# A change to a kernel

A Trainium2 kernel in Tile for eight cores. Each change is traced through the code before it is run; then its result is given, and at the end why.

## The inputs

From the reference program:

~~~python
kernel_name = 'mk_audio_tower_d1_tok_audfeat512_r4_236433'
~~~

The reference program's inputs, by name, type and shape, before any split over the cores:

~~~text
x: bfloat16 [16, 64, 750]
L0_tok_w1: bfloat16 [202, 808]
L0_tok_b1: bfloat16 [808]
L0_tok_w2: bfloat16 [808, 128]
L0_tok_b2: bfloat16 [128]
L0_attn_W_qkv: bfloat16 [128, 1536]
L0_attn_W_out: bfloat16 [512, 128]
L0_attn_b_out: bfloat16 [128]
L0_ffn_Wr: bfloat16 [128, 8]
L0_ffn_W1: bfloat16 [8, 128, 512]
L0_ffn_b1: bfloat16 [8, 512]
L0_ffn_W2: bfloat16 [8, 512, 128]
L0_ffn_b2: bfloat16 [8, 128]
~~~

## The kernel

This version passes the check below.

~~~python
import math
import numpy as np
import concourse.bass as bass
from concourse import mybir
from concourse.kernels.custom_comms.mesh import tile_mesh_allgather_device
F32 = mybir.dt.float32
F16 = mybir.dt.float16
BF = mybir.dt.bfloat16
ALU = mybir.AluOpType
AF = mybir.ActivationFunctionType
AX = mybir.AxisListType.X
GROUPS = [list(range(8))]
TINY = 1e-9
KWAYS = 16
ROUNDS = 5
WARM = 4
def input_shard_spec():
    return {"x": (("core_a", "core_b", "hbm"), None, None)}
def _dft_table():
    n = np.arange(200)[:, None]
    k = np.arange(101)[None, :]
    ang = 2.0 * np.pi * ((n * k) % 200) / 200.0
    c, s = np.cos(ang), -np.sin(ang)
    s[:, 0] = 0.0
    s[:, 100] = 0.0
    full = np.stack([c, s], axis=1)
    hi = full.astype(np.float16)
    lo = (full - hi.astype(np.float64)).astype(np.float16)
    t = np.stack([hi, lo], axis=1).reshape(2, 100, 2, 2, 101)
    return np.ascontiguousarray(t.transpose(1, 0, 2, 3, 4))
def kernel(tc, ins, outs):
    nc = tc.nc
    out = outs[0]
    dft_d = nc.inline_tensor(_dft_table(), name="dft_const")
    id_d = nc.inline_tensor(np.eye(128, dtype=np.float32), name="ident_const")
    sel = np.zeros((128, 4, 128), np.float16)
    for p in range(128):
        m = (p % 64) // 2
        if m < 4:
            sel[p, m, :] = -1.0
    sel_d = nc.inline_tensor(sel, name="sel_const")
    small = np.zeros((128, 64), np.float32)
    small[:, 0] = np.arange(128) % 16 + 1
    small[:, 8:24] = np.arange(128)[:, None] % 16 == np.arange(16)[None, :]
    small[:, 24] = -0.5
    small[:, 25] = TINY
    small[:, 26] = math.e
    small[:, 27] = 0.5
    small_d = nc.inline_tensor(small, name="small_const")
    ij = np.add.outer(np.arange(9), np.arange(9)).astype(np.float32)
    ij[0, 0] = 1e-30
    rec_d = nc.inline_tensor(np.tile((1.0 / ij).reshape(1, 81), (128, 1)).astype(np.float32), name="rec_const")
    with (
        tc.sbuf_pool(name="const", bufs=1) as cst,
        tc.sbuf_pool(name="work", bufs=2) as wk,
        tc.sbuf_pool(name="one", bufs=1) as one,
        tc.psum_pool(name="ps", bufs=1) as pp,
    ):
        def ps2(shape, dtype=F32):
            return pp.tile(shape, dtype, name="pwide", tag="pwide", bufs=2)
        def psr(shape, dtype=F32):
            return pp.tile(shape, dtype, name="prow", tag="prow", bufs=2)
        def ps1(shape, dtype=F32):
            return pp.tile(shape, dtype, name="pnarrow", tag="pnarrow", bufs=2)
        nc.scalar.preload_act_table_set("natural_log_exp_and_others")
        xt = one.tile([128, 800], BF, name="xt")
        nc.sync.dma_start(out=xt[:, 0:750], in_=ins["x"][:].rearrange("b c f -> (b c) f"))
        idf = cst.tile([128, 128], F32, name="idf")
        nc.scalar.dma_start(out=idf[:], in_=id_d[:, :])
        dft = cst.tile([100, 2, 2, 2, 101], F16, name="dft")
        nc.scalar.dma_start(out=dft[:], in_=dft_d[:])
        w1t = cst.tile([102, 2, 808], BF, name="w1t")
        w1 = ins["L0_tok_w1"]
        nc.sync.dma_start(out=w1t[0:101, 0, :], in_=w1[0:101, :])
        nc.sync.dma_start(out=w1t[0:101, 1, :], in_=w1[101:202, :])
        nc.sync.dma_start(out=w1t[101:102, 0, :], in_=ins["L0_tok_b1"][:].unsqueeze(0))
        w2t = cst.tile([102, 8, 128], BF, name="w2t")
        nc.sync.dma_start(out=w2t[0:101, :, :], in_=ins["L0_tok_w2"][:].rearrange("(m p) d -> p m d", p=101))
        nc.sync.dma_start(out=w2t[101:102, 0, :], in_=ins["L0_tok_b2"][:].unsqueeze(0))
        wqkv = cst.tile([128, 1536], BF, name="wqkv")
        nc.sync.dma_start(out=wqkv[:], in_=ins["L0_attn_W_qkv"][:, :])
        wo = cst.tile([128, 4, 128], BF, name="wo")
        nc.sync.dma_start(out=wo[:], in_=ins["L0_attn_W_out"][:].rearrange("(m p) d -> p m d", p=128))
        small = cst.tile([128, 64], F32, name="small")
        nc.sync.dma_start(out=small[:], in_=small_d[:, :])
        rec = cst.tile([128, 81], F32, name="rec")
        nc.sync.dma_start(out=rec[:], in_=rec_d[:, :])
        sel = cst.tile([128, 4, 128], F16, name="sel")
        nc.sync.dma_start(out=sel[:], in_=sel_d[:])
        bout = cst.tile([128, 128], BF, name="bout")
        nc.sync.dma_start(out=bout[:], in_=ins["L0_attn_b_out"][:].partition_broadcast(128))
        wr = cst.tile([128, 8], BF, name="wr")
        nc.sync.dma_start(out=wr[:], in_=ins["L0_ffn_Wr"][:, :])
        fw1 = cst.tile([128, 8, 512], BF, name="fw1")
        nc.sync.dma_start(out=fw1[:], in_=ins["L0_ffn_W1"][:].rearrange("e d f -> d e f"))
        fb1 = cst.tile([1, 8, 512], BF, name="fb1")
        nc.sync.dma_start(out=fb1[:], in_=ins["L0_ffn_b1"][:].unsqueeze(0))
        fw2 = cst.tile([128, 8, 4, 128], BF, name="fw2")
        nc.sync.dma_start(out=fw2[:], in_=ins["L0_ffn_W2"][:].rearrange("e (p c) d -> p e c d", c=4))
        fb2 = cst.tile([128, 8, 128], BF, name="fb2")
        nc.sync.dma_start(out=fb2[:], in_=ins["L0_ffn_b2"][:].partition_broadcast(128))
        nc.vector.memset(xt[:, 750:800], 0.0)
        ones_h = cst.tile([128, 128], F16, name="ones_h")
        nc.vector.memset(ones_h[:], 1.0)
        warm_in = cst.tile([128, 512], F16, name="warm_in")
        nc.vector.memset(warm_in[:], 1.0)
        def keep_warm(dst, n):
            for _ in range(n):
                nc.tensor.matmul(dst, ones_h[:], warm_in[:, 0 : dst.shape[1]], start=True, stop=True)
        keep_warm(psr([128, 512])[:], 3)
        idb = cst.tile([128, 128], BF, name="idb")
        nc.vector.tensor_copy(idb[:], idf[:])
        idh = cst.tile([128, 128], F16, name="idh")
        nc.vector.tensor_copy(idh[:], idf[:])
        featA = one.tile([102, 512], F16, name="featA")
        nc.gpsimd.memset(featA[:], 1.0)
        featB = one.tile([101, 512], F16, name="featB")
        h1T = one.tile([102, 8, 512], F16, name="h1T")
        nc.gpsimd.memset(h1T[:, 0, :], 1.0)
        ones_f = cst.tile([128, 128], F32, name="ones_f")
        nc.gpsimd.memset(ones_f[:], 1.0)
        t16 = [one.tile([128, 128], F16, name=f"t16_{u}") for u in range(4)]
        cnd = [one.tile([128, 8, 2, 9], F32, name=f"cnd_{u}") for u in range(4)]
        rst = cst.tile([128, 16, 9], F32, name="rst")
        nc.gpsimd.memset(rst[:], 1.0)
        nc.gpsimd.memset(rst[:, :, 0:1], 0.0)
        for u in range(4):
            nc.gpsimd.memset(t16[u][:], 0.0)
            nc.gpsimd.memset(cnd[u][:, :, 0, 0:1], -1.0)
            nc.gpsimd.memset(cnd[u][:, :, 1, 0:1], 0.0)
        nc.gpsimd.tensor_scalar_mul(w1t[0:101, 1, :], w1t[0:101, 1, :], -4.0)
        pt = ps1([100, 2, 4, 128], BF)
        for s in range(4):
            for kc in range(2):
                nc.tensor.transpose(pt[:, kc, s, :], xt[:, s * 200 + kc * 100 : s * 200 + kc * 100 + 100], idb[:])
        xT = one.tile([100, 2, 2, 2, 64, 2], BF, name="xT")
        for b in range(2):
            for sh in range(2):
                src = pt[:, :, 2 * sh : 2 * sh + 2, b * 64 : (b + 1) * 64]
                dst = xT[:, :, b, :, :, sh]
                if sh == 0:
                    nc.vector.tensor_copy(dst, src)
                else:
                    nc.scalar.copy(dst, src)
        def ln_stats(src):
            st = wk.tile([128, 6], F32, name="st", tag="st", bufs=3)
            mv = wk.tile([128, 2], F32, name="mv", tag="mv", bufs=3)
            nc.vector.bn_stats(st[:], src)
            nc.vector.bn_aggr(mv[:], st[:])
            rs = wk.tile([128, 1], F32, name="rs", tag="rs", bufs=3)
            nc.gpsimd.tensor_scalar_add(rs[:], mv[:, 1:2], 1e-5)
            nc.gpsimd.tensor_tensor(rs[:], rs[:], small[:, 24:25], ALU.pow)
            return src, mv, rs
        def ln_apply(ln, dstT, shift=0.0):
            src, mv, rs = ln
            xn = wk.tile([128, 128], F16, name="xn", tag="xn", bufs=3)
            nc.vector.tensor_scalar(xn[:], src, mv[:, 0:1], rs[:], ALU.subtract, ALU.mult)
            pq = ps1([128, 128], F16)
            nc.tensor.transpose(pq[:], xn[:], idh[:])
            if shift:
                nc.scalar.activation(dstT, pq[:], AF.Identity, bias=ones_f[:, 0:1])
            else:
                nc.scalar.copy(dstT, pq[:])
        def layernorm(src, dstT):
            ln_apply(ln_stats(src), dstT)
        hres = [one.tile([128, 2, 128], F32, name=f"hres{b}") for b in range(2)]
        xnT = one.tile([128, 512], F16, name="xnT")
        x2T = one.tile([128, 512], F16, name="x2T")
        pdft = []
        for b in range(2):
            pd = ps1([101, 2, 256])
            rhs = xT[:, :, b].rearrange("p k a c d -> p k (a c d)")
            for ri in range(2):
                for i in range(4):
                    kc, hl = i // 2, i % 2
                    nc.tensor.matmul(pd[:, ri, :], dft[:, kc, hl, ri, :], rhs[:, kc, :], start=(i == 0), stop=(i == 3))
            pdft.append(pd)
        keep_warm(psr([128, 512])[:], 7)
        keep_warm(psr([128, 512])[:], 7)
        pw = ps1([128, 4, 128], BF)
        for m in range(4):
            nc.tensor.transpose(pw[:, m, :], wqkv[:, 1024 + m * 128 : 1152 + m * 128], idb[:])
        wvT = cst.tile([128, 4, 128], BF, name="wvT")
        nc.vector.tensor_copy(wvT[:], pw[:])
        pv = ps2([128, 2, 4, 128])
        for m in range(4):
            for hf in range(2):
                sl = slice(hf * 64, hf * 64 + 64)
                nc.tensor.matmul(pv[:, hf, m, :], wvT[sl, m, :], wo[sl, m, :], start=True, stop=True)
        wvo = cst.tile([128, 8, 128], F16, name="wvo")
        nc.vector.tensor_copy(wvo[:], pv[:].rearrange("p a m d -> p (a m) d"))
        sqs, rr, tt, qs = [], [], [], []
        for b in range(2):
            cs = slice(b * 256, (b + 1) * 256)
            pd = pdft[b]
            sq = wk.tile([101, 2, 256], F32, name="sq", tag="sq")
            nc.scalar.activation(sq[:], pd[:], AF.Square, bias=small[0:101, 25:26])
            ss = wk.tile([101, 256], F32, name="ss", tag="ss")
            nc.vector.scalar_tensor_tensor(ss[:], sq[:, 0, :], 1e-18, sq[:, 1, :], ALU.max, ALU.add)
            lg = wk.tile([101, 256], F32, name="lg", tag="lg")
            nc.scalar.activation(lg[:], ss[:], AF.Ln)
            r = wk.tile([101, 256], F32, name="r", tag="r")
            nc.scalar.activation(r[:], lg[:], AF.Exp, scale=0.5)
            nc.gpsimd.tensor_copy(featA[0:101, cs], r[:])
            den = wk.tile([101, 256], F32, name="den", tag="den")
            ai = wk.tile([101, 256], F32, name="ai", tag="ai")
            nc.scalar.activation(ai[:], pd[:, 1, :], AF.Abs)
            nc.vector.tensor_tensor(den[:], ai[:], r[:], ALU.add)
            ld = wk.tile([101, 256], F32, name="ld", tag="ld")
            nc.scalar.activation(ld[:], den[:], AF.Ln)
            inv = wk.tile([101, 256], F32, name="inv", tag="inv")
            nc.scalar.activation(inv[:], ld[:], AF.Exp, scale=-1.0)
            t = wk.tile([101, 256], F32, name="t", tag="t")
            nc.vector.scalar_tensor_tensor(t[:], pd[:, 0, :], TINY, inv[:], ALU.add, ALU.mult)
            q = wk.tile([101, 256], F32, name="q", tag="q")
            nc.vector.tensor_scalar(q[:], pd[:, 1, :], 0.0, 0.5, ALU.is_ge, ALU.subtract)
            tt.append(t)
            qs.append(q)
        keep_warm(psr([128, 512])[:], 6)
        keep_warm(psr([128, 512])[:], 6)
        for b in range(2):
            cs = slice(b * 256, (b + 1) * 256)
            at = wk.tile([101, 256], F32, name="at", tag="at")
            nc.scalar.activation(at[:], tt[b][:], AF.Arctan)
            nc.vector.scalar_tensor_tensor(featB[:, cs], at[:], math.pi / 4, qs[b][:], ALU.subtract, ALU.mult)
        for b in range(2):
            cs = slice(b * 256, (b + 1) * 256)
            for mh in range(2):
                ph = ps2([101, 4, 256])
                for mm in range(4):
                    ms = slice((mh * 4 + mm) * 101, (mh * 4 + mm + 1) * 101)
                    nc.tensor.matmul(ph[:, mm, :], w1t[0:102, 0, ms], featA[:, cs], start=True, stop=False)
                    nc.tensor.matmul(ph[:, mm, :], w1t[0:101, 1, ms], featB[:, cs], start=False, stop=True)
                nc.scalar.activation(h1T[0:101, mh * 4 : mh * 4 + 4, cs], ph[:], AF.Gelu)
            p2 = ps1([128, 2, 128])
            for t in range(2):
                ts_ = slice(b * 256 + t * 128, b * 256 + t * 128 + 128)
                for m in range(8):
                    k = 102 if m == 0 else 101
                    nc.tensor.matmul(p2[:, t, :], h1T[0:k, m, ts_], w2t[0:k, m, :], start=(m == 0), stop=(m == 7))
            for t in range(2):
                layernorm(p2[:, t, :], xnT[:, b * 256 + t * 128 : b * 256 + t * 128 + 128])
            nc.vector.tensor_tensor(hres[b][:], p2[:], bout[:].unsqueeze(1).to_broadcast([128, 2, 128]), ALU.add)
        neg = cst.tile([128, 128], BF, name="neg")
        nc.gpsimd.memset(neg[:], -1.0 / 128)
        pos = cst.tile([1, 128], BF, name="pos")
        nc.gpsimd.memset(pos[:], 1.0 / 128)
        w1u = cst.tile([128, 8, 512], F16, name="w1u")
        for e in range(8):
            pu = psr([128, 512])
            nc.tensor.matmul(pu[:], neg[:], fw1[:, e, :], start=True, stop=False)
            nc.tensor.matmul(pu[:], pos[:], fb1[:, e, :], start=False, stop=True)
            nc.vector.tensor_tensor(w1u[:, e, :], fw1[:, e, :], pu[:], ALU.add)
        ways_h = cst.tile([128, KWAYS], F16, name="ways_h")
        nc.vector.tensor_copy(ways_h[:], small[:, 8 : 8 + KWAYS])
        wrr = cst.tile([128, 128], BF, name="wrr")
        nc.vector.tensor_copy(wrr[:].rearrange("p (e k) -> p e k", k=16), wr[:].unsqueeze(2).to_broadcast([128, 8, 16]))
        wsq = cst.tile([128, 128], F32, name="wsq")
        nc.gpsimd.tensor_tensor(wsq[:], wrr[:], wrr[:], ALU.mult)
        pn = ps1([128, 2])
        nc.tensor.matmul(pn[:, 0:1], wsq[:], ones_f[:, 0:1], start=True, stop=True)
        nc.tensor.matmul(pn[:, 1:2], wrr[:], ones_h[:, 0:1], start=True, stop=True)
        bnd = cst.tile([128, 1], F32, name="bnd")
        nc.vector.tensor_scalar(bnd[:], pn[:, 0:1], 128.0 * 1.02, 1e-12, ALU.mult, ALU.add)
        nc.gpsimd.tensor_tensor(bnd[:], bnd[:], small[:, 27:28], ALU.pow)
        lgx = one.tile([128, 514], F32, name="lgx")
        nc.vector.tensor_copy(lgx[:, 512:513], bnd[:])
        nc.vector.tensor_tensor(lgx[:, 513:514], pn[:, 1:2], bnd[:], ALU.subtract)
        qT, kT, vp = {}, {}, {}
        def att_qk(b, k_engine):
            cs = slice(b * 256, (b + 1) * 256)
            qT[b] = wk.tile([128, 4, 256], F16, name="qT", tag="qT")
            kT[b] = wk.tile([128, 4, 256], F16, name="kT", tag="kT")
            pq = ps2([128, 4, 256])
            for m in range(4):
                nc.tensor.matmul(pq[:, m, :], wqkv[:, m * 128 : m * 128 + 128], xnT[:, cs], start=True, stop=True)
            nc.scalar.mul(qT[b][:], pq[:], 0.125)
            pk = ps2([128, 4, 256])
            for m in range(4):
                nc.tensor.matmul(pk[:, m, :], wqkv[:, 512 + m * 128 : 640 + m * 128], xnT[:, cs], start=True, stop=True)
            if k_engine == "v":
                nc.vector.tensor_copy(kT[b][:], pk[:])
            else:
                nc.scalar.copy(kT[b][:], pk[:])
        def att_v(b):
            vp[b] = wk.tile([128, 2, 8, 128], F16, name="vp", tag="vp")
            for t in range(2):
                pv = ps2([128, 8, 128])
                for hh in range(2):
                    nc.tensor.matmul(
                        pv[:, hh * 4 : hh * 4 + 4, :].rearrange("p a d -> p (a d)"),
                        xnT[:, b * 256 + t * 128 : b * 256 + t * 128 + 128],
                        wvo[:, hh * 4 : hh * 4 + 4, :].rearrange("p a d -> p (a d)"),
                        start=True, stop=True,
                    )
                nc.scalar.copy(vp[b][:, t], pv[:])
        class Unit:
            def __init__(self, u):
                self.u, self.b, self.t = u, u // 2, u % 2
                self.c = cnd[u]
                self.pz = {}
            def rows(self, r):
                mp, hf = r // 2, r % 2
                q, k = qT[self.b], kT[self.b]
                sl = slice(hf * 64, hf * 64 + 64)
                pz = psr([128, 2, 256])
                for mm in range(2):
                    m = mp * 2 + mm
                    nc.tensor.matmul(pz[:, mm, :], q[sl, m, self.t * 128 : self.t * 128 + 128], k[sl, m, :], start=True, stop=True)
                self.pz[r] = pz
            def tops(self, r):
                mp, hf = r // 2, r % 2
                for mm in range(2):
                    g = hf * 4 + mp * 2 + mm
                    for a in range(2):
                        nc.vector.max(self.c[:, g, a, 1:9], self.pz[r][:, mm, a * 128 : a * 128 + 128])
            def cands(self):
                cum = wk.tile([128, 8, 2, 9], F32, name="cum", tag="cum")
                nc.vector.tensor_tensor_scan(
                    cum[:].rearrange("p g a i -> p (g a i)"), rst[:].rearrange("p g i -> p (g i)"),
                    self.c[:].rearrange("p g a i -> p (g a i)"), 0.0, ALU.mult, ALU.add)
                self.cb = wk.tile([128, 8, 81], F32, name="cb", tag="cb")
                cb4 = self.cb[:].rearrange("p g (i j) -> p g i j", j=9)
                nc.gpsimd.tensor_tensor(
                    cb4, cum[:, :, 0, :].unsqueeze(3).to_broadcast([128, 8, 9, 9]),
                    cum[:, :, 1, :].unsqueeze(2).to_broadcast([128, 8, 9, 9]), ALU.add)
                nc.gpsimd.tensor_tensor(self.cb[:], self.cb[:], rec[:].unsqueeze(1).to_broadcast([128, 8, 81]), ALU.mult)
            def start(self):
                self.tau = wk.tile([128, 8], F32, name="tau", tag="tau", bufs=4)
                nc.vector.reduce_max(self.tau[:], self.cb[:], AX)
            def tau_rows(self, warm=0):
                view = t16[self.u][:].rearrange("p (h m l) -> p h m l", h=2, l=2)
                tv = self.tau[:].rearrange("p (h m) -> p h m", h=2)
                nc.vector.tensor_copy(view[:, :, 0:4, 0], tv)
                nc.vector.tensor_tensor(view[:, :, 0:4, 1], tv, view[:, :, 0:4, 0], ALU.subtract)
                ptau = ps1([128, 512])
                keep_warm(ptau[:, 128:512], warm)
                nc.tensor.matmul(ptau[:, 0:128], t16[self.u][:], idh[:], start=True, stop=True)
                self.tT = wk.tile([128, 128], F16, name="tT", tag="tT", bufs=4)
                nc.scalar.copy(self.tT[:], ptau[:, 0:128])
            def relu_pass(self, engines):
                q, k = qT[self.b], kT[self.b]
                self.aT = wk.tile([128, 2, 8, 128], F16, name="aT", tag="aT", bufs=4)
                for jt in range(2):
                    pz = ps2([128, 2, 4, 128])
                    for m in range(4):
                        for hf in range(2):
                            sl = slice(hf * 64, hf * 64 + 64)
                            nc.tensor.matmul(pz[:, hf, m, :], sel[sl, m, :], self.tT[sl, :], start=True, stop=False)
                        for hf in range(2):
                            sl = slice(hf * 64, hf * 64 + 64)
                            nc.tensor.matmul(pz[:, hf, m, :], k[sl, m, jt * 128 : jt * 128 + 128], q[sl, m, self.t * 128 : self.t * 128 + 128], start=False, stop=True)
                    src = pz[:].rearrange("p h m i -> p (h m) i")
                    if engines[jt] == "a":
                        nc.scalar.activation(self.aT[:, jt], src, AF.Relu)
                    else:
                        nc.vector.tensor_scalar_max(self.aT[:, jt], src, 0.0)
            def marks(self):
                self.mk = wk.tile([128, 2, 8, 128], F16, name="mk", tag="mk")
                for jt in range(2):
                    nc.vector.tensor_single_scalar(self.mk[:, jt], self.aT[:, jt], 0.0, ALU.is_gt)
            def sums(self):
                self.psk = ps1([128, 2, 8])
                for w, src in ((0, self.aT), (1, self.mk)):
                    for g in range(8):
                        for jt in range(2):
                            nc.tensor.matmul(self.psk[:, w, g : g + 1], src[:, jt, g, :], ones_h[:, 0:1], start=(jt == 0), stop=(jt == 1))
            def newton(self):
                rk = wk.tile([128, 8], F32, name="rk", tag="rk")
                nc.vector.tensor_scalar_max(rk[:], self.psk[:, 1, :], 1.0)
                nc.vector.reciprocal(rk[:], rk[:])
                dl = wk.tile([128, 8], F32, name="dl", tag="dl")
                nc.vector.scalar_tensor_tensor(dl[:], self.psk[:, 0, :], -1.0, rk[:], ALU.add, ALU.mult)
                tau2 = wk.tile([128, 8], F32, name="tau", tag="tau", bufs=4)
                nc.vector.tensor_tensor(tau2[:], self.tau[:], dl[:], ALU.add)
                self.tau = tau2
            def values(self):
                self.po = ps1([128, 128])
                n = 0
                for jt in range(2):
                    for g in range(8):
                        nc.tensor.matmul(self.po[:], self.aT[:, jt, g, :], vp[self.b][:, jt, g, :], start=(n == 0), stop=(n == 15))
                        n += 1
            def norm(self):
                h = hres[self.b][:, self.t, :]
                nc.vector.tensor_tensor(h, self.po[:], h, ALU.add)
                self.ln = ln_stats(h)
            def finish(self):
                ln_apply(self.ln, x2T[:, self.u * 128 : self.u * 128 + 128], 1.0)
        un = [Unit(u) for u in range(4)]
        ysb = one.tile([128, 8, 4, 128], BF, name="ysb")
        fw1v = w1u[:].rearrange("d e (p c) -> d e p c", c=4)
        g1s = {}
        def ffn_up(b, e):
            g1 = wk.tile([128, 4, 256], BF, name="g1", tag="g1", bufs=4)
            pf = ps2([128, 4, 256])
            for fc in range(4):
                nc.tensor.matmul(pf[:, fc, :], fw1v[:, e, :, fc], x2T[:, b * 256 : b * 256 + 256], start=True, stop=True)
            nc.scalar.activation(g1[:], pf[:], AF.Gelu)
            g1s[b, e] = g1
        def ffn_down(b, e):
            g1 = g1s[b, e]
            py = psr([128, 2, 128])
            for t in range(2):
                for fc in range(4):
                    nc.tensor.matmul(py[:, t, :], g1[:, fc, t * 128 : t * 128 + 128], fw2[:, e, fc, :], start=(fc == 0), stop=(fc == 3))
            nc.vector.tensor_tensor(ysb[:, e, b * 2 : b * 2 + 2], py[:], fb2[:, e, :].unsqueeze(1).to_broadcast([128, 2, 128]), ALU.add)
        def at(u):
            return un[u] if 0 <= u < 4 else None
        with tc.manual_schedule(engines={mybir.EngineType.PE, mybir.EngineType.Activation, mybir.EngineType.DVE}):
            att_qk(0, "v")
            for r in range(2):
                un[0].rows(r)
            un[0].tops(0)
            un[0].rows(2)
            un[0].tops(1)
            un[0].rows(3)
            att_qk(1, "a")
            un[0].tops(2)
            un[1].rows(0)
            un[0].tops(3)
            un[1].rows(1)
            un[0].cands()
            att_v(0)
            un[1].tops(0)
            un[1].rows(2)
            un[1].tops(1)
            un[1].rows(3)
            att_v(1)
            un[1].tops(2)
            un[2].rows(0)
            for w in range(6):
                A, B, G, C, D = at(w), at(w - 1), at(w - 2), at(w + 1), at(w + 2)
                if A:
                    A.start()
                    A.tau_rows(WARM)
                if w == 0:
                    C.tops(3)
                    D.rows(1)
                    C.cands()
                if B:
                    B.sums()
                if A:
                    A.relu_pass("aa")
                if D:
                    D.tops(0)
                    D.rows(2)
                if B:
                    B.newton()
                    B.tau_rows()
                if D:
                    D.tops(1)
                    D.rows(3)
                if G:
                    G.values()
                    G.norm()
                if B:
                    B.relu_pass("aa" if A else "av")
                if A:
                    A.marks()
                if D:
                    D.tops(2)
                    if w < 1:
                        un[3].rows(0)
                if G:
                    G.finish()
                if D:
                    D.tops(3)
                    if w < 1:
                        un[3].rows(1)
                    D.cands()
        plr = ps1([128, 512])
        nc.tensor.matmul(plr[:], wrr[:], x2T[:], start=True, stop=True)
        nc.vector.tensor_copy(lgx[:, 0:512], plr[:])
        ex = one.tile([128, 514], F32, name="ex")
        with tc.collective(replica_groups=GROUPS, shared_outs=[ex[:]], sems=1) as cc:
            (recv,) = cc.sems
            inc = cc.remote_dma_broadcast_einops(ex[:], lgx[:], remote_sem=recv, rearrange="R (S k) t -> S (R k) t", sizes={"k": 16})
            cc.wait_inc(recv, inc, acquire=[ex[:]])
        plt = ps1([128, 4, 8])
        for t in range(4):
            nc.tensor.matmul(plt[:, t, :], x2T[:, t * 128 : t * 128 + 128], wr[:], start=True, stop=True)
        lt = one.tile([128, 4, 8], F32, name="lt")
        nc.vector.tensor_copy(lt[:], plt[:])
        mt = one.tile([128, 8], F32, name="mt")
        nc.vector.reduce_max(mt[:], lt[:].rearrange("p t e -> p e t"), AX)
        pm = ps1([8, 128])
        nc.tensor.transpose(pm[:], mt[:], idf[:])
        mr = one.tile([8, 1], F32, name="mr")
        nc.vector.reduce_max(mr[:], pm[:], AX)
        md = one.tile([8, 8], F32, name="md")
        nc.vector.tensor_scalar_mul(md[:], idf[0:8, 0:8], mr[:, 0:1])
        pmb = ps1([128, 8])
        nc.tensor.matmul(pmb[:], ones_f[0:8, :], md[:], start=True, stop=True)
        ed = one.tile([128, 4, 8], F32, name="ed")
        nc.vector.tensor_tensor(ed[:], lt[:], pmb[:].unsqueeze(1).to_broadcast([128, 4, 8]), ALU.subtract)
        ms = one.tile([1, 16], F32, name="ms")
        nc.vector.tensor_copy(ms[:, 0:8], pmb[0:1, :])
        ep = one.tile([128, 4, 8], F32, name="ep")
        nc.gpsimd.tensor_tensor(ep[:].rearrange("p t e -> p (t e)"), small[:, 26:27].to_broadcast([128, 32]), ed[:].rearrange("p t e -> p (t e)"), ALU.pow)
        srch = {}
        def search_init():
            step = one.tile([128, ROUNDS], F32, name="step")
            for i in range(ROUNDS):
                nc.vector.tensor_scalar_mul(step[:, i : i + 1], ex[:, 512:513] if i == 0 else step[:, i - 1 : i], (2.0 if i == 0 else 1.0) / (KWAYS + 1))
            th = wk.tile([128, 1], F32, name="th", tag="th")
            nc.vector.scalar_tensor_tensor(th[:], small[:, 0:1], step[:, 0:1], ex[:, 513:514], ALU.mult, ALU.add)
            srch.update(step=step, lo=ex[:, 513:514], th=th)
        def search_round(i):
            step, lo = srch["step"], srch["lo"]
            jk = wk.tile([128, 512], F16, name="jk", tag="jk")
            ct = wk.tile([128, 1], F16, name="ct", tag="ct")
            with nc.allow_low_precision("counts up to 512 are exact in fp16"):
                nc.vector.tensor_scalar(jk[:], ex[:, 0:512], srch["th"][:, 0:1], None, ALU.is_ge, ALU.add, accum_out=ct[:])
            if i + 1 < ROUNDS:
                base = wk.tile([128, 1], F32, name="base", tag="base")
                nc.vector.scalar_tensor_tensor(base[:], small[:, 0:1], step[:, i + 1 : i + 2], lo, ALU.mult, ALU.add)
            pc = ps1([128, KWAYS])
            nc.tensor.matmul(pc[:], ct[:, 0:1].to_broadcast([128, 128]), ways_h[:], start=True, stop=True)
            ge = wk.tile([128, KWAYS], F32, name="ge", tag="ge")
            ns = wk.tile([128, 1], F32, name="ns", tag="ns")
            nc.vector.tensor_scalar(ge[:], pc[:], 1023.5, None, ALU.is_ge, ALU.add, accum_out=ns[:])
            if i + 1 < ROUNDS:
                th = wk.tile([128, 1], F32, name="th", tag="th")
                nc.vector.scalar_tensor_tensor(th[:], ns[:], step[:, i : i + 1], base[:], ALU.mult, ALU.add)
                srch["th"] = th
            lo2 = wk.tile([128, 1], F32, name="lo", tag="lo")
            nc.vector.scalar_tensor_tensor(lo2[:], ns[:], step[:, i : i + 1], lo, ALU.mult, ALU.add)
            srch["lo"] = lo2[:]
        msg = one.tile([8, 16], F32, name="msg")
        def share_sums():
            pe_ = ps1([1, 32])
            nc.tensor.matmul(pe_[:], ones_f[:, 0:1], ep[:].rearrange("p t e -> p (t e)"), start=True, stop=True)
            nc.vector.reduce_sum(ms[:, 8:16], pe_[:].rearrange("o (t e) -> o e t", e=8), AX)
            with tc.collective(replica_groups=GROUPS, shared_outs=[msg[:]], sems=1) as cc:
                (recv,) = cc.sems
                inc = cc.remote_dma_broadcast_einops(msg[:], ms[:], remote_sem=recv, repeat="R p c -> S (R p) c")
                cc.wait_inc(recv, inc, acquire=[msg[:]])
        ef = one.tile([128, 4, 8], F32, name="ef")
        def scale_sums():
            pms = ps1([8, 2, 8])
            for i in range(2):
                nc.tensor.transpose(pms[:, i, :], msg[:, i * 8 : i * 8 + 8], idf[0:8, 0:8])
            gm = one.tile([8, 1], F32, name="gm")
            nc.vector.reduce_max(gm[:], pms[:, 0, :], AX)
            d = one.tile([8, 9], F32, name="d")
            nc.vector.tensor_scalar(d[:, 0:8], pms[:, 0, :], gm[:, 0:1], None, ALU.subtract)
            nc.vector.tensor_scalar(d[:, 8:9], mr[:], gm[:, 0:1], None, ALU.subtract)
            pw_ = one.tile([8, 9], F32, name="pw_")
            nc.gpsimd.tensor_tensor(pw_[:], small[0:8, 26:27].to_broadcast([8, 9]), d[:], ALU.pow)
            sp = one.tile([8, 8], F32, name="sp")
            nc.vector.tensor_tensor(sp[:], pms[:, 1, :], pw_[:, 0:8], ALU.mult)
            sm = one.tile([8, 1], F32, name="sm")
            nc.vector.reduce_sum(sm[:], sp[:], AX)
            nc.vector.reciprocal(sm[:], sm[:])
            md2 = one.tile([8, 8], F32, name="md2")
            nc.vector.tensor_scalar(md2[:], idf[0:8, 0:8], sm[:, 0:1], pw_[:, 8:9], ALU.mult, ALU.mult)
            pfb = ps1([128, 8])
            nc.tensor.matmul(pfb[:], ones_f[0:8, :], md2[:], start=True, stop=True)
            nc.vector.tensor_tensor(ef[:], ep[:], pfb[:].unsqueeze(1).to_broadcast([128, 4, 8]), ALU.mult)
        allt = one.tile([1, 8], F32, name="allt")
        def share_threshold():
            with tc.collective(replica_groups=GROUPS, shared_outs=[allt[:]], sems=1) as cc:
                (recv,) = cc.sems
                inc = cc.remote_dma_broadcast_einops(allt[:].rearrange("p (r c) -> p r c", c=1), srch["lo"][0:1, :], remote_sem=recv, repeat="R p c -> S p R c")
                cc.wait_inc(recv, inc, acquire=[allt[:]])
        search_init()
        for i in range(ROUNDS):
            search_round(i)
            if i == 2:
                share_sums()
        share_threshold()
        scale_sums()
        todo = [(0, e) for e in range(8)] + [(1, e) for e in range(8)]
        for n, be in enumerate(todo):
            ffn_up(*be)
            if n:
                ffn_down(*todo[n - 1])
        ffn_down(*todo[-1])
        pbt = ps1([128, 8])
        nc.tensor.matmul(pbt[:], ones_f[0:1, :], allt[:], start=True, stop=True)
        wm = one.tile([128, 4, 8], F32, name="wm")
        nc.vector.tensor_tensor(wm[:], lt[:], pbt[:].unsqueeze(1).to_broadcast([128, 4, 8]), ALU.is_ge)
        wb = one.tile([128, 4, 8], F32, name="wb")
        nc.vector.tensor_tensor(wb[:], wm[:], ef[:], ALU.mult)
        mine = one.tile([128, 4, 128], BF, name="mine")
        ov = out.rearrange("(r b) (p t) d -> p b r (t d)", r=8, b=2, t=2)
        for b in range(2):
            pc2 = ps1([128, 2, 128])
            for t2 in range(2):
                t = b * 2 + t2
                for n, e in enumerate((5, 0, 6, 1, 2, 3, 7, 4)):
                    dg = wk.tile([128, 128], BF, name="dg", tag="dg", bufs=32)
                    if e == 5:
                        nc.gpsimd.tensor_scalar_mul(dg[:], idb[:], wb[:, t, e : e + 1])
                    elif e > 5:
                        nc.scalar.mul(dg[:], idb[:], wb[:, t, e : e + 1])
                    else:
                        nc.vector.tensor_scalar_mul(dg[:], idb[:], wb[:, t, e : e + 1])
                    nc.tensor.matmul(pc2[:, t2, :], dg[:], ysb[:, e, t, :], start=(n == 0), stop=(n == 7))
            nc.vector.tensor_tensor(mine[:, b * 2 : b * 2 + 2, :], pc2[:], hres[b][:], ALU.add)
            every = one.tile([128, 8, 256], BF, name=f"every{b}")
            tile_mesh_allgather_device(tc, every[:], mine[:, b * 2 : b * 2 + 2, :].rearrange("p t d -> p (t d)"), "R p f -> S p R f", replica_groups=GROUPS)
            nc.sync.dma_start(out=ov[:, b, 0:4], in_=every[:, 0:4, :])
            nc.scalar.dma_start(out=ov[:, b, 4:8], in_=every[:, 4:8, :])
~~~

## The check

Each version is built for the chip and then run in the instruction-level simulator with its race detector on. The run must end, and the outputs must be finite and agree with the reference within bounds. A version can fail by a data race, a semaphore race, a deadlock, NaN or inf, wrong values, a read of memory that it has not written, or a refusal by the build. The simulator fills memory that was never written with NaN and refuses most reads of bytes that still belong to an earlier tile. Tile gives a tile its slot at its first write; tiles of one tag take their slots in the order in which the code first writes them, while other ready work may be reordered; a deadlock over slots is found when the kernel is built. The race detector takes semaphore waits and drains, with what follows from them, as order. Queue order serves between TensorE's matmuls and transposes, except in the row-tile case below; on another engine it does not order a compute instruction's write after an earlier compute instruction's read, whatever the distance. It also counts as data races, when nothing orders them, two engines on one PSUM bank and 32-partition quadrant, reads included; two matmuls from different row tiles of one tiling mode into one bank and quadrant; and two Pool instructions in which different Q7 cores both read or both write the same 16 partitions, the cores being counted from each operand's start partition. A wait on an engine's compute instruction covers its earlier compute instructions. Most reads of SBUF or PSUM bytes last written under another tensor's name are refused, padding included.

## Change 1, to the kernel above

~~~diff
--- before.py
+++ after.py
@@ -14,6 +14,8 @@
 KWAYS = 16
 ROUNDS = 5
 WARM = 4
+FAR = 0.25
+PASSES = 8
 def input_shard_spec():
     return {"x": (("core_a", "core_b", "hbm"), None, None)}
 def _dft_table():
@@ -164,6 +166,8 @@
         def layernorm(src, dstT):
             ln_apply(ln_stats(src), dstT)
         hres = [one.tile([128, 2, 128], F32, name=f"hres{b}") for b in range(2)]
+        hatt = [one.tile([128, 2, 128], F32, name=f"hatt{b}") for b in range(2)]
+        far = one.tile([128, 32], F32, name="far")
         xnT = one.tile([128, 512], F16, name="xnT")
         x2T = one.tile([128, 512], F16, name="x2T")
         pdft = []
@@ -365,7 +369,7 @@
                     for g in range(8):
                         for jt in range(2):
                             nc.tensor.matmul(self.psk[:, w, g : g + 1], src[:, jt, g, :], ones_h[:, 0:1], start=(jt == 0), stop=(jt == 1))
-            def newton(self):
+            def newton(self, check=False):
                 rk = wk.tile([128, 8], F32, name="rk", tag="rk")
                 nc.vector.tensor_scalar_max(rk[:], self.psk[:, 1, :], 1.0)
                 nc.vector.reciprocal(rk[:], rk[:])
@@ -374,6 +378,9 @@
                 tau2 = wk.tile([128, 8], F32, name="tau", tag="tau", bufs=4)
                 nc.vector.tensor_tensor(tau2[:], self.tau[:], dl[:], ALU.add)
                 self.tau = tau2
+                if check:
+                    nc.gpsimd.tensor_scalar_mul(rk[:], rk[:], FAR)
+                    nc.gpsimd.tensor_tensor(far[:, self.u * 8 : self.u * 8 + 8], dl[:], rk[:], ALU.subtract)
             def values(self):
                 self.po = ps1([128, 128])
                 n = 0
@@ -382,8 +389,8 @@
                         nc.tensor.matmul(self.po[:], self.aT[:, jt, g, :], vp[self.b][:, jt, g, :], start=(n == 0), stop=(n == 15))
                         n += 1
             def norm(self):
-                h = hres[self.b][:, self.t, :]
-                nc.vector.tensor_tensor(h, self.po[:], h, ALU.add)
+                h = hatt[self.b][:, self.t, :]
+                nc.vector.tensor_tensor(h, self.po[:], hres[self.b][:, self.t, :], ALU.add)
                 self.ln = ln_stats(h)
             def finish(self):
                 ln_apply(self.ln, x2T[:, self.u * 128 : self.u * 128 + 128], 1.0)
@@ -446,7 +453,7 @@
                     D.tops(0)
                     D.rows(2)
                 if B:
-                    B.newton()
+                    B.newton(True)
                     B.tau_rows()
                 if D:
                     D.tops(1)
@@ -469,6 +476,28 @@
                     if w < 1:
                         un[3].rows(1)
                     D.cands()
+        isfar = one.tile([128, 32], F32, name="isfar")
+        nfar = one.tile([128, 1], F32, name="nfar")
+        nc.vector.tensor_scalar(isfar[:], far[:], 0.0, None, ALU.is_gt, ALU.add, accum_out=nfar[:])
+        pfar = ps1([1, 1])
+        nc.tensor.matmul(pfar[:], nfar[:], ones_f[:, 0:1], start=True, stop=True)
+        anyfar = one.tile([1, 1], mybir.dt.int32, name="anyfar")
+        nc.vector.tensor_copy(anyfar[:], pfar[:])
+        flag = nc.values_load(anyfar[0:1, 0:1], engines=[mybir.EngineType.PE, mybir.EngineType.Activation, mybir.EngineType.DVE, mybir.EngineType.Pool], min_val=0, max_val=4096)
+        with tc.If(flag > 0):
+            for _ in range(PASSES):
+                for x in un:
+                    x.tau_rows()
+                    x.relu_pass("av")
+                    x.marks()
+                    x.sums()
+                    x.newton()
+            for x in un:
+                x.tau_rows()
+                x.relu_pass("av")
+                x.values()
+                x.norm()
+                x.finish()
         plr = ps1([128, 512])
         nc.tensor.matmul(plr[:], wrr[:], x2T[:], start=True, stop=True)
         nc.vector.tensor_copy(lgx[:, 0:512], plr[:])
@@ -598,7 +627,7 @@
                     else:
                         nc.vector.tensor_scalar_mul(dg[:], idb[:], wb[:, t, e : e + 1])
                     nc.tensor.matmul(pc2[:, t2, :], dg[:], ysb[:, e, t, :], start=(n == 0), stop=(n == 7))
-            nc.vector.tensor_tensor(mine[:, b * 2 : b * 2 + 2, :], pc2[:], hres[b][:], ALU.add)
+            nc.vector.tensor_tensor(mine[:, b * 2 : b * 2 + 2, :], pc2[:], hatt[b][:], ALU.add)
             every = one.tile([128, 8, 256], BF, name=f"every{b}")
             tile_mesh_allgather_device(tc, every[:], mine[:, b * 2 : b * 2 + 2, :].rearrange("p t d -> p (t d)"), "R p f -> S p R f", replica_groups=GROUPS)
             nc.sync.dma_start(out=ov[:, b, 0:4], in_=every[:, 0:4, :])
~~~

### Trace

1. The hunks in order.
   - Constants `FAR = 0.25` and `PASSES = 8`.
   - New bufs=1 tiles: `hatt0`/`hatt1` ([128, 2, 128] F32, 1 KiB per partition each) and `far` ([128, 32] F32).
   - `newton(self, check=False)`: with `check`, two Pool instructions act on `rk` and `dl` and write `far[:, u*8 : u*8+8]`.
   - `norm` now writes `hatt` and reads `hres` and `self.po`.
   - The loop calls `B.newton(True)`.
   - After the manual schedule: `isfar`, `nfar`, a matmul into `pfar` (tag `pnarrow`), `anyfar` (int32), `values_load`, and a `tc.If` with 8 passes over the four units plus a final pass. Tags touched include `tau`, `tT`, `aT`, `mk`, `rk`, `dl`, `xn`, `st`, `mv`, `rs`, `pnarrow` and `pwide`.
   - The last add reads `hatt[b]` in place of `hres[b]`.

2. Space. The new bufs=1 tiles cost 2 x 1024 + 128 + 128 and a few small ones, about 2.3 KiB per partition. A rough sum gives about 56 KiB in `cst`, about 45 KiB in `one` and about 86 KiB in `wk`, so near 187 KiB against about 208 KiB usable. The growth is small, no tag gains slots, and no PSUM tag is added. Space closes.

3. The check in `newton`. Are the Pool operands legal? `nc.gpsimd.tensor_scalar_mul(rk[:], rk[:], FAR)` and the subtract of `dl` and `rk` read and write SBUF only. `self.psk` is read by VectorE, not by Pool, so the rule in the Trainium skill's PSUM page that GpSimd cannot touch PSUM is kept. Consecutive Pool instructions use the same partitions on the same cores, and every operand starts at partition 0. VectorE reads `rk` for `dl` before Pool overwrites it, and Tile tracks that pair. Closed.

4. Is every column of `far` written before `isfar` reads it? `B = at(w - 1)` runs for w = 1, 2, 3, 4, so units 0, 1, 2, 3 write columns 0:8, 8:16, 16:24, 24:32. All 32 columns are written. Closed.

5. `hatt`. `G = at(w - 2)` runs for w = 2..5, so `norm` writes `hatt[0][:, 0]`, `hatt[0][:, 1]`, `hatt[1][:, 0]`, `hatt[1][:, 1]`. Every byte is written before `ln_stats(h)` and before the last add. `hres` is kept intact, so a second `norm` in the branch starts from the right base. The operands are one PSUM input and one SBUF input, which VectorE allows. Closed.

6. The flag. `accum_out=nfar[:]` is F32; the matmul reads F32 `nfar` and F32 `ones_f` into [1, 1]; `tensor_copy` converts to int32 in SBUF. The count is at most 128 x 32 = 4096, which equals `max_val=4096`. No operand is out of place. The internals of `values_load` are left out, and nothing printed contradicts the call.

7. The branch keeps old state alive. `x.tau_rows()` reads `self.tau`, and the first trip inside the `If` reads the `tau` tile that each unit held when the main loop ended. Before the change, the last reader of that tile was the second `tau_rows` in the loop. The tag is `tag="tau", bufs=4`, so the question is whether four slots hold what must now stay alive.

8. First writes of tag `tau`, in code order. `A.start()` makes one tile for unit w, and `B.newton(True)` makes one for unit w-1 later in the same trip.
   - w=0: t0.
   - w=1: t1, then t0' (from t0).
   - w=2: t2, then t1' (from t1).
   - w=3: t3, then t2' (from t2).
   - w=4: t3' (from t3).

9. Slots by hand.
   - t0 takes slot 0, t1 slot 1 and t0' slot 2. t0 is last read by the add `tau2[:], self.tau[:], dl[:]` that writes t0', so slot 0 then becomes free.
   - t2 takes slot 3.
   - t1' takes slot 0. After its write t1 is done, and slot 1 is free.
   - w=3: t3 takes slot 1. The live tiles are now t0' (2), t1' (0), t2 (3) and t3 (1), and all four slots are full.
   - t2' comes next. Its writing instruction is `nc.vector.tensor_tensor(tau2[:], self.tau[:], dl[:], ALU.add)`, which reads t2, so t2 cannot be released first. t3 is still needed by unit 3's own `newton` at w=4.

10. Can t0' or t1' be released there? In the old code, t0' was last read by `B.tau_rows()` at w=1, so its slot was free by w=3. In the new code, un[0] still holds t0' as `self.tau`, because no later `newton` ran for unit 0 in the loop. The first trip of `for _ in range(PASSES)` therefore reads t0' in `un[0].tau_rows()`, and its `newton` reads it once more. The same holds for t1' and un[1]. A tile's release depends on all of its accessors, and those accessors stand in the `If`.

11. Could the `If` run early enough to free them? Its condition depends on `flag`, which depends on `far`, all 32 columns. Columns 16:24 come from unit 2's `newton(True)`, the same call that writes t2'. Columns 24:32 need unit 3's `newton`, whose `psk` comes from later work in the manual schedule. In addition, VectorE is in `manual_schedule`, so its later work stands behind t2' in the given order. The write of t2' waits for a slot, the slot waits for the `If`, and the `If` waits behind t2'. The cycle closes on every schedule.

12. Could a freer choice of slots avoid it? The count does not depend on rotation: t0', t1', t2, t3 and t2' must coexist, which is five tiles in four slots. The `If` has the same defect of its own. On entry it holds t0', t1', t2', t3', and `un[0].newton()` needs a fifth tile while the other three taus wait for their turn and t0' is an input of the write.

13. The remaining tags. `aT` and `tT` have 4 slots, and the branch rewrites `self.aT` and `self.tT` before reading them, so no old tile is carried in. `vp`, `qT` and `kT` hold two tiles each, one per b, and both may stay live because no third is allocated. `mk` and `psk` are used within one unit's pass. `cb` is not read there. `x2T` is written by `finish` both in the loop and in the branch, before `plr` reads it. None of these adds a fault.

14. Weighing. The operands, `far`, `hatt` and the space hold up. The `tau` tag does not: the new reads in the `If` extend t0' and t1' past the point where t2' needs a slot, with all four slots held. It does not depend on data or on whether the flag is set, since slots are assigned when the kernel is built. The forecast is a deadlock over the slots of `tau`, found by the build.

Verdict before the run: it deadlocks (chance of passing: 3 in 100).

### Result

The version deadlocked.

~~~text
concourse.bass_interp.DeadlockException: Deadlock detected!
Tile tau_1121 (needed by I-1122, InstTensorTensor from kernel.py::379) is waiting for a slot of tag 'tau' (without tag= or offset=, a tile's tag is its name) of pool 'work' (bufs=4); all of that tag's slots are held by tau_1034, tau_797, tau_867, tau_954.
If the tiles on a line above must be live at the same time, raise bufs= for their tag or give some of them another tag.
Core 0, ins I-1125, InstTensorCopy from kernel.py::338 deadlocked waiting for instruction I-1122, InstTensorTensor from kernel.py::379 to complete in instruction I-1125
Core 0, ins I-1126, InstTensorTensor from kernel.py::339 deadlocked waiting for instruction I-1122, InstTensorTensor from kernel.py::379 to complete in instruction I-1126
Core 0, ins I-1126, InstTensorTensor from kernel.py::339 deadlocked waiting for instruction I-1125, InstTensorCopy from kernel.py::338 to complete in instruction I-1126
Core 0, ins I-1128, InstMatmult from kernel.py::342 deadlocked waiting for instruction I-1126, InstTensorTensor from kernel.py::339 to complete in instruction I-1128
Core 0, ins I-1128, InstMatmult from kernel.py::342 deadlocked waiting for instruction I-1125, InstTensorCopy from kernel.py::338 to complete in instruction I-1128
Core 0, ins I-1130, InstTensorCopy from kernel.py::344 deadlocked waiting for instruction I-1128, InstMatmult from kernel.py::342 to complete in instruction I-1130
Core 0, ins I-1132, InstMatmult from kernel.py::389 deadlocked waiting for instruction I-1128, InstMatmult from kernel.py::342 to start in instruction I-1132
Core 0, ins I-1133, InstMatmult from kernel.py::389 deadlocked waiting for instruction I-1132, InstMatmult from kernel.py::389 to start in instruction I-1133
Core 0, ins I-1133, InstMatmult from kernel.py::389 deadlocked waiting for instruction I-1128, InstMatmult from kernel.py::342 to start in instruction I-1133
Core 0, ins I-1134, InstMatmult from kernel.py::389 deadlocked waiting fo
~~~

## Trying a fix

Steps 9 to 11 found it: tau_1121, written by I-1122 at line 379, is t2', and tau_1034, tau_797, tau_867, tau_954 hold all four slots. Five taus must coexist there, and again at the first `newton` in the `If`, so both `tag="tau"` calls need more slots.

~~~diff
--- before.py
+++ after.py
@@ -331,5 +331,5 @@
                 nc.gpsimd.tensor_tensor(self.cb[:], self.cb[:], rec[:].unsqueeze(1).to_broadcast([128, 8, 81]), ALU.mult)
             def start(self):
-                self.tau = wk.tile([128, 8], F32, name="tau", tag="tau", bufs=4)
+                self.tau = wk.tile([128, 8], F32, name="tau", tag="tau", bufs=9)
                 nc.vector.reduce_max(self.tau[:], self.cb[:], AX)
             def tau_rows(self, warm=0):
@@ -376,5 +376,5 @@
                 dl = wk.tile([128, 8], F32, name="dl", tag="dl")
                 nc.vector.scalar_tensor_tensor(dl[:], self.psk[:, 0, :], -1.0, rk[:], ALU.add, ALU.mult)
-                tau2 = wk.tile([128, 8], F32, name="tau", tag="tau", bufs=4)
+                tau2 = wk.tile([128, 8], F32, name="tau", tag="tau", bufs=9)
                 nc.vector.tensor_tensor(tau2[:], self.tau[:], dl[:], ALU.add)
                 self.tau = tau2
~~~

Five slots cover the loop and the first `newton` in the `If`. Nine also cover the case that the four taus carried in stay held until the join, beside four replacements and one in flight. The five added slots hold 32 bytes each per partition, so space closes. The remaining risk is a second fault in `values_load` or the branch, which the slot deadlock kept from running; the other tags rewrite their tiles before reading them. Chance of passing: 77 in 100.

The patched version passed the check.

The pass confirms that the slot shortage is gone and that `values_load` and the branch build; the patched version was not run on a chip. The patch cures the fault and adds no order. It gives up only slot space. The forecast's "the other tags rewrite their tiles before reading them" is false: the branch reads `qT`, `kT` and `vp` as the loop left them.

## Why change 1 failed

A tile keeps its slot at least until its last accessor, here one inside the `If`. For tiles that must be live together, the message's own remedy is to `raise bufs=` or to give some of them another tag. The same `bufs=4` lines passed before the change because each new tau was last read by the second `tau_rows` inside the loop, so units 0 and 1 had released theirs by w=3.

On a chip. The build stops while the instructions are being ordered, so no program exists and nothing reaches a chip.

The trace in hindsight. Steps 9 to 11 decided it, and they hold: five tiles live at w=3, four slots, and the branch behind the waiting add.

Step 2 is false in "about 86 KiB in `wk`": the large tags alone, from `sq` to `dg`, with `xn`, add up to 92,096 bytes, about 90 KiB. Its "about 56 KiB in `cst`" is also off: the tiles there add up to about 54 KiB. The total is near 190 KiB, still under the limit.

Step 12's second shortage, inside the `If`, needs a fifth tile already at its first `newton`; `bufs=9` removes it from the patched version. Step 6 left the inside of `values_load` open; the pass of the patched version settles that it builds there.

To carry over. When a change moves the last access of a tile later, as a read after the loop that rotates its tag does, recount the tiles live at each first write of that tag, including the input of the write itself, against `bufs=`.
